# A change to a kernel

A Trainium2 kernel in Tile for eight cores. Each change is traced through the code before it is run; then its result is given, and at the end why.

## The inputs

From the reference program:

~~~python
kernel_name = 'mk_xattn_ffn_d2_seqx_r4_a006cb'
~~~

The reference program's inputs, by name, type and shape, before any split over the cores:

~~~text
x: bfloat16 [4, 512, 512]
ctx_1024: bfloat16 [4, 512, 256]
fside_BxSx2_0: bfloat16 [4, 512, 2]
L0_xattn_Wq: bfloat16 [128, 256]
L0_xattn_bq: bfloat16 [128]
L0_xattn_Wk: bfloat16 [128, 256]
L0_xattn_bk: bfloat16 [128]
L0_ffn_gate_w: bfloat16 [8, 512]
L0_ffn_gate_proj: bfloat16 [8, 352, 512]
L0_ffn_up_proj: bfloat16 [8, 352, 512]
L0_ffn_down_proj: bfloat16 [8, 512, 352]
L1_xattn_Wq: bfloat16 [512, 512]
L1_xattn_Wkv: bfloat16 [256, 1024]
L1_xattn_Wout: bfloat16 [512, 512]
L1_xattn_bout: bfloat16 [512]
L1_ffn_Wg: bfloat16 [1408, 512]
L1_ffn_Wu: bfloat16 [1408, 512]
L1_ffn_Wd: bfloat16 [512, 1408]
L1_ffn_Wr: bfloat16 [8, 512]
L1_ffn_Ag: bfloat16 [8, 16, 512]
L1_ffn_Bg: bfloat16 [8, 1408, 16]
L1_ffn_Au: bfloat16 [8, 16, 512]
L1_ffn_Bu: bfloat16 [8, 1408, 16]
L1_ffn_Ad: bfloat16 [8, 16, 1408]
L1_ffn_Bd: bfloat16 [8, 512, 16]
~~~

## The kernel

This version passes the check below.

~~~python
import numpy as np
import concourse.bass as bass
from concourse import mybir
BF = mybir.dt.bfloat16
FH = mybir.dt.float16
F32 = mybir.dt.float32
U32 = mybir.dt.uint32
A = mybir.AluOpType
AF = mybir.ActivationFunctionType
X = mybir.AxisListType.X
EPS = 1e-5
CORES = [list(range(8))]
FO = (0, 128, 224)
def input_shard_spec():
    return {
        "x": (("core_a", "core_b"), "hbm", None),
        "ctx_1024": (("core_a", "core_b"), None, None),
        "fside_BxSx2_0": (("core_a", "core_b"), None, None),
    }
def _const_table():
    f = 10000.0 ** (-np.arange(4, dtype=np.float64) / 4)
    fk = np.tile(np.concatenate([f, f]), (128, 1))
    iota8 = np.tile(np.arange(8), (128, 1))
    rows = (np.arange(128) >= 32).astype(np.float32)[:, None]
    return np.concatenate([fk, iota8, rows, np.eye(128)], axis=1).astype(np.float32)
def kernel(tc, ins, outs):
    nc = tc.nc
    V, S, G, T, D = nc.vector, nc.scalar, nc.gpsimd, nc.tensor, nc.sync
    from contextlib import ExitStack
    es = ExitStack()
    with es:
        cst = es.enter_context(tc.sbuf_pool(name="cst", bufs=1))
        wrk = es.enter_context(tc.sbuf_pool(name="wrk", bufs=2))
        ps = es.enter_context(tc.psum_pool(name="ps", bufs=1))
        es0 = ExitStack()
        w0w = es0.enter_context(tc.sbuf_pool(name="w0w", bufs=1))
        def ct(shape, dt, name):
            return cst.tile(shape, dt, name=name)
        PB = {"s": 3, "gu": 2, "acc": 1, "aacc": 1, "av": 1}
        def bank(tag, name, shape=None, dt=F32):
            return ps.tile(shape or [128, 512], dt, name=name, tag=tag, bufs=PB[tag])
        RB = {"pe": 6, "rp": 2, "l12": 2, "l3": 2, "l4": 2}
        def r1k(name, tag, dt=FH, shape=None):
            return wrk.tile(shape or [128, 512], dt, name=name, tag=tag, bufs=RB[tag])
        TB = {"lT12": 4, "lT3": 2, "lT4": 4}
        xt = [ct([128, 512], BF, f"xt{t}") for t in range(2)]
        tab = ct([128, 145], F32, "tab")
        bqk = ct([128, 2], BF, "bqk")
        pos = ct([128, 6, 2], BF, "pos")
        ctxT = ct([128, 2, 512], BF, "ctxT")
        wq0 = ct([128, 2, 128], BF, "wq0")
        wk0 = ct([128, 2, 128], BF, "wk0")
        tab_d = nc.inline_tensor(_const_table(), name="tabc")
        mhalf = ct([128, 1], F32, "mhalf")
        warm = ct([128, 1], F32, "warm")
        fk = ct([128, 2, 4], F32, "fk")
        V.memset(mhalf[:], -0.5)
        for h in range(4):
            V.memset(fk[:, :, h : h + 1], float(10000.0 ** (-h / 4)))
        S.dma_start(out=xt[0][:], in_=ins["x"][0, 0:128, :])
        S.dma_start(out=pos[:, 0:4, :], in_=ins["fside_BxSx2_0"][0].rearrange("(j p) c -> p j c", p=128))
        S.dma_start(out=xt[1][:], in_=ins["x"][0, 128:256, :])
        S.dma_start(out=bqk[:, 0:1], in_=ins["L0_xattn_bq"].rearrange("(p o) -> p o", o=1))
        S.dma_start(out=bqk[:, 1:2], in_=ins["L0_xattn_bk"].rearrange("(p o) -> p o", o=1))
        S.dma_start(out=tab[:], in_=tab_d[:, :])
        S.activation(out=warm[:], in_=mhalf[:], func=AF.Sin)
        D.dma_start(out=ctxT[:], in_=ins["ctx_1024"][0], transpose=True)
        D.dma_start(out=wq0[:], in_=ins["L0_xattn_Wq"][:, :], transpose=True)
        D.dma_start(out=wk0[:], in_=ins["L0_xattn_Wk"][:, :], transpose=True)
        pid = G.partition_id()
        half = (pid % 2) * 256
        with nc.allow_non_contiguous_dma(reason="four-byte rows"):
            G.dma_start(
                out=pos[:, 4:6, :],
                in_=ins["fside_BxSx2_0"][0, bass.ds(half, 256), :].rearrange("(t p) c -> p t c", p=128),
            )
        iota8 = tab[:, 8:16]
        rowm = tab[:, 16:17]
        identF = tab[:, 17:145]
        rw = ct([16, 512], BF, "rw")
        wkv = wrk.tile([128, 2, 1024], BF, name="wkv", tag="wkvo", bufs=1)
        D.dma_start(out=rw[0:8, :], in_=ins["L0_ffn_gate_w"][:, :])
        D.dma_start(out=rw[8:16, :], in_=ins["L1_ffn_Wr"][:, :])
        D.dma_start(out=wkv[:], in_=ins["L1_xattn_Wkv"].rearrange("(k p) n -> p k n", p=128))
        gpf = ins["L0_ffn_gate_proj"].rearrange("e f d -> (e f) d")
        upf = ins["L0_ffn_up_proj"].rearrange("e f d -> (e f) d")
        dnf = ins["L0_ffn_down_proj"].rearrange("e d f -> (e d) f")
        gT, uT, d01, d2 = [], [], [], []
        wqn = ct([128, 4, 512], BF, "wqn")
        boutb = ct([128, 512], BF, "boutb")
        bnat = [
            cst.tile([128, 8, 176], BF, name="bgn"),
            cst.tile([128, 8, 176], BF, name="bun"),
            cst.tile([128, 8, 64], BF, name="bdn"),
        ]
        for c in range(4):
            r = slice(c * 704, (c + 1) * 704)
            q = slice(c * 1024, (c + 1) * 1024)
            gT.append(w0w.tile([128, 4, 704], BF, name=f"gT{c}"))
            uT.append(w0w.tile([128, 4, 704], BF, name=f"uT{c}"))
            d01.append(w0w.tile([128, 2, 1024], BF, name=f"d01_{c}"))
            d2.append(w0w.tile([128, 1, 1024], BF, name=f"d2_{c}"))
            D.dma_start(out=gT[c][:], in_=gpf[r, :], transpose=True)
            D.dma_start(out=uT[c][:], in_=upf[r, :], transpose=True)
            D.dma_start(out=d01[c][:], in_=dnf[q, 0:256], transpose=True)
            D.dma_start(out=d2[c][:], in_=dnf[q, 224:352], transpose=True)
        D.dma_start(out=wqn[:], in_=ins["L1_xattn_Wq"].rearrange("(k p) n -> p k n", p=128))
        D.dma_start(
            out=boutb[:], in_=ins["L1_xattn_bout"].rearrange("(o n) -> o n", o=1).to_broadcast([128, 512])
        )
        D.dma_start(out=bnat[0][:], in_=ins["L1_ffn_Bg"].rearrange("e (p a) r -> p e (a r)", a=11))
        D.dma_start(out=bnat[1][:], in_=ins["L1_ffn_Bu"].rearrange("e (p a) r -> p e (a r)", a=11))
        D.dma_start(out=bnat[2][:], in_=ins["L1_ffn_Bd"].rearrange("e (p a) r -> p e (a r)", a=4))
        identH = ct([128, 128], FH, "identH")
        identB = ct([128, 128], BF, "identB")
        ang = ct([128, 2, 6, 8], F32, "ang")
        kk1 = ct([128, 2, 6, 8], F32, "kk1")
        sc = ct([128, 2, 6, 8], F32, "sc")
        C16 = ct([128, 6, 8, 2], F32, "C16")
        nS8 = ct([128, 6, 8], F32, "nS8")
        S8 = sc[:, 1]
        def rope_tables():
            V.tensor_tensor(
                out=ang[:, 1].rearrange("p j (c h) -> p j c h", c=2),
                in0=pos[:].unsqueeze(3).to_broadcast([128, 6, 2, 4]),
                in1=fk[:].unsqueeze(1).to_broadcast([128, 6, 2, 4]),
                op=A.mult,
            )
            V.tensor_scalar_add(ang[:, 0], ang[:, 1], float(np.pi / 2))
            MAGIC = 12582912.0
            V.tensor_scalar(
                out=kk1[:], in0=ang[:], scalar1=float(1 / (2 * np.pi)), scalar2=MAGIC, op0=A.mult, op1=A.add
            )
            V.tensor_scalar(
                out=kk1[:], in0=kk1[:], scalar1=MAGIC, scalar2=float(-2 * np.pi), op0=A.subtract, op1=A.mult
            )
            V.tensor_tensor(out=kk1[:], in0=kk1[:], in1=ang[:], op=A.add)
            S.activation(out=sc[:], in_=kk1[:], func=AF.Sin)
            S.activation(out=warm[:], in_=mhalf[:], func=AF.Exp)
            G.tensor_copy(C16[:], sc[:, 0].unsqueeze(3).to_broadcast([128, 6, 8, 2]))
            G.tensor_scalar(out=nS8[:], in0=sc[:, 1], scalar1=-1.0, scalar2=None, op0=A.mult)
        def ln_stats(src, nm):
            st = wrk.tile([128, 6], F32, name="st_" + nm, tag="st_" + nm, bufs=1)
            mv = wrk.tile([128, 2], F32, name="mv_" + nm, tag="mv_" + nm, bufs=1)
            ve = wrk.tile([128, 1], F32, name="ve_" + nm, tag="ve_" + nm, bufs=1)
            rs = wrk.tile([128, 1], F32, name="rs_" + nm, tag="rs_" + nm, bufs=1)
            V.bn_stats(out=st[:], in_=src)
            V.bn_aggr(out=mv[:], in_=st[:])
            V.tensor_scalar_add(ve[:], mv[:, 1:2], EPS)
            G.tensor_tensor(out=rs[:], in0=ve[:], in1=mhalf[:], op=A.pow)
            return mv, rs
        def ln_apply(src, dst, stats):
            mv, rs = stats
            V.tensor_scalar(out=dst, in0=src, scalar1=mv[:, 0:1], scalar2=rs[:], op0=A.subtract, op1=A.mult)
        def layernorm(src, dst, nm):
            ln_apply(src, dst, ln_stats(src, nm))
        def top2(lg, nm):
            t8 = wrk.tile([128, 8], F32, name="t8" + nm, tag="t8" + nm[0])
            ix = wrk.tile([128, 8], U32, name="ix" + nm, tag="ix" + nm[0])
            ixf = wrk.tile([128, 2], F32, name="ixf" + nm, tag="ixf" + nm[0])
            oh = wrk.tile([128, 2, 8], F32, name="oh" + nm, tag="oh" + nm[0])
            V.max(out=t8[:], in_=lg)
            V.max_index(out=ix[:], in_max=t8[:], in_values=lg)
            V.tensor_copy(ixf[:], ix[:, 0:2])
            for s in range(2):
                V.tensor_scalar(out=oh[:, s, :], in0=iota8, scalar1=ixf[:, s : s + 1], scalar2=None, op0=A.is_equal)
            return t8, oh
        def transposed(src, nm, tag, eng, ltag):
            p = bank(tag, "tp" + nm, [128, 4, 128], FH)
            for k in range(4):
                T.transpose(p[:, k, :], src[:, k * 128 : (k + 1) * 128], identH[:])
            dst = wrk.tile([128, 4, 128], FH, name="lT" + nm, tag=ltag, bufs=TB[ltag])
            if eng is S:
                S.copy(dst[:], p[:])
            else:
                V.tensor_copy(dst[:], p[:])
            return dst
        gates = {}
        def gate_act(pg, F, tanh, key):
            g = gates[key] = wrk.tile([128, 2, 128], FH, name="ga", tag="ga", bufs=6)
            S.activation(
                out=g[:, 0:F], in_=pg[:, 0, 0:F], func=AF.Tanh if tanh else AF.Silu, scale=0.5 if tanh else 1.0
            )
        def gate_mul(pg, F, tanh, key):
            g = gates.pop(key)
            if tanh:
                V.scalar_tensor_tensor(
                    out=g[:, 0:F], in0=g[:, 0:F], scalar=1.0, in1=pg[:, 0, 0:F], op0=A.add, op1=A.mult
                )
            return g
        xr = [ct([128, 512], F32, f"xr{t}") for t in range(2)]
        l2T, twB, twZ = [], [], []
        TANH = {(0, 0): False, (0, 1): True, (1, 0): True, (1, 1): False}
        def router0(t):
            p = bank("gu", "rt", [128, 8])
            for k in range(4):
                T.matmul(p[:], lhsT=l2T[t][:, k, :], rhs=rwT[:, k, 0:8], start=k == 0, stop=k == 3)
            yield
            lg = wrk.tile([128, 8], F32, name="lg", tag="lg")
            V.tensor_copy(lg[:], p[:])
            t8, oh = top2(lg[:], f"r{t}")
            c = 0.25 if TANH[0, t] else 0.5
            w2 = wrk.tile([128, 2], F32, name="w2", tag="w2")
            ee = wrk.tile([128, 1], F32, name="ee", tag="ee")
            V.tensor_tensor(out=ee[:], in0=t8[:, 0:1], in1=t8[:, 1:2], op=A.subtract)
            S.activation(out=ee[:], in_=ee[:], func=AF.Tanh, scale=0.5)
            for k, sg in ((0, c), (1, -c)):
                V.tensor_scalar(out=w2[:, k : k + 1], in0=ee[:], scalar1=sg, scalar2=c, op0=A.mult, op1=A.add)
            tw = wrk.tile([128, 8], F32, name="tw", tag="tw")
            twh = wrk.tile([128, 8], FH, name="twh", tag="twh")
            V.tensor_scalar(out=tw[:], in0=oh[:, 0, :], scalar1=w2[:, 0:1], scalar2=None, op0=A.mult)
            V.scalar_tensor_tensor(out=twh[:], in0=oh[:, 1, :], scalar=w2[:, 1:2], in1=tw[:], op0=A.mult, op1=A.add)
            yield
            yield
            yield
            twB.append(ct([128, 8, 128], FH, f"twB{t}"))
            twZ.append(ct([128, 8, 128], FH, f"twZ{t}"))
            for e4 in range(2):
                p = bank("gu", "twb", [128, 4, 128])
                for ei in range(4):
                    e = e4 * 4 + ei
                    T.matmul(
                        p[:, ei, :],
                        lhsT=twh[:, e : e + 1].to_broadcast([128, 128]),
                        rhs=identH[:],
                        start=True,
                        stop=True,
                    )
                S.copy(twB[t][:, e4 * 4 : e4 * 4 + 4, :], p[:])
            V.tensor_scalar(out=twZ[t][:], in0=twB[t][:], scalar1=rowm, scalar2=None, op0=A.mult)
        Kx = ct([128, 8, 512], FH, "Kx")
        Vx = ct([128, 4, 32, 17], BF, "Vx")
        Qz = [ct([128, 8, 4, 128], FH, f"Qz{t}") for t in range(2)]
        krx = [ct([128, 32, 32], FH, f"krx{j}") for j in range(2)]
        qrx = [ct([128, 32, 32], FH, f"qrx{t}") for t in range(2)]
        def rope_steps(p, j, dst):
            ra = r1k("ra", "rp")
            rb = r1k("rb", "rp")
            V.tensor_tensor(
                out=ra[:].rearrange("p (h d) -> p h d", h=32),
                in0=p[:].rearrange("p (h d) -> p h d", h=32),
                in1=C16[:, j].rearrange("p a b -> p (a b)").unsqueeze(1).to_broadcast([128, 32, 16]),
                op=A.mult,
            )
            yield
            pv = p[:].rearrange("p (h d two) -> p h d two", h=32, two=2)
            rv = rb[:].rearrange("p (h d two) -> p h d two", h=32, two=2)
            for o, s in ((0, nS8[:, j]), (1, S8[:, j])):
                V.tensor_tensor(
                    out=rv[:, :, :, o], in0=pv[:, :, :, 1 - o], in1=s.unsqueeze(1).to_broadcast([128, 32, 8]), op=A.mult
                )
            yield
            V.tensor_tensor(
                out=dst[:, :, 0:16],
                in0=ra[:].rearrange("p (h d) -> p h d", h=32),
                in1=rb[:].rearrange("p (h d) -> p h d", h=32),
                op=A.add,
            )
            yield
        def clear_keys():
            G.memset(Vx[:, :, :, 16:17], 1.0)
            for j in range(2):
                G.memset(krx[j][:, :, 17:32], 0.0)
                G.memset(krx[j][:, :, 16:17], 1.0)
        def clear_queries():
            for t in range(2):
                tc.keep_in_program_order(G.memset(qrx[t][:, :, 16:32], 0.0))
                for g in range(8):
                    tc.keep_in_program_order(G.memset(Qz[t][:, g], 0.0))
        def vals(j):
            p = bank("av", "vv")
            for c in range(2):
                T.matmul(
                    p[:],
                    lhsT=ctxT[:, c, j * 128 : (j + 1) * 128],
                    rhs=wkv[:, c, 512:1024],
                    start=c == 0,
                    stop=c == 1,
                )
            S.copy(Vx[:, j, :, 0:16], p[:].rearrange("p (h d) -> p h d", h=32))
        kps = {}
        def keys_mm(j):
            p = kps[j] = bank("aacc", "kk")
            for c in range(2):
                T.matmul(
                    p[:],
                    lhsT=ctxT[:, c, j * 128 : (j + 1) * 128],
                    rhs=wkv[:, c, 0:512],
                    start=c == 0,
                    stop=c == 1,
                )
        def keys_t(j):
            p = bank("av", "kxp", [128, 8, 128], FH)
            for g in range(8):
                T.transpose(
                    p[:, g, :], krx[j % 2][:, 4 * g : 4 * g + 4, :].rearrange("p h u -> p (h u)"), identH[:]
                )
            S.copy(Kx[:, :, j * 128 : (j + 1) * 128], p[:])
        bgT = ct([128, 1408], BF, "bgT")
        buT = ct([128, 1408], BF, "buT")
        bdT = ct([128, 512], BF, "bdT")
        def lora_b():
            srts = {}
            def sort(n_):
                src, na = bnat[n_], NA[n_]
                srts[n_] = wrk.tile([128, 11, 128], BF, name="srt", tag="srt", bufs=2)
                tc.keep_in_program_order(
                    G.tensor_copy(
                        srts[n_][:, 0:na, :].rearrange("p a (e r) -> p a e r", e=8),
                        src[:].rearrange("p e (a r) -> p a e r", a=na),
                    )
                )
            NA = (11, 11, 4)
            sort(0)
            sort(1)
            yield
            for n_, dst in enumerate((bgT, buT, bdT)):
                na = NA[n_]
                dv = dst[:].rearrange("p (q a) -> p a q", a=na)
                for a0 in range(0, na, 4):
                    an = min(4, na - a0)
                    p = bank("aacc", "bt", [128, 4, 128], BF)
                    for a in range(an):
                        T.transpose(p[:, a, :], srts[n_][:, a0 + a, :], identB[:])
                    yield
                    S.copy(dv[:, a0 : a0 + an, :], p[:, 0:an, :])
                if n_ == 0:
                    sort(2)
        GROUPS0, last_mm = [], [None]
        for e in range(0, 8, 2):
            GROUPS0 += [[(e, 0), (e, 1)], [(e + 1, 0), (e + 1, 1)], [(e, 2), (e + 1, 2)]]
        def ffn0(t, tags):
            acc = bank("acc", f"acc0_{t}")
            N = len(GROUPS0)
            pgs, hws = {}, {}
            n = 0
            for k in range(N + 2):
                if k < N:
                    pg = pgs[k] = bank(tags[k % len(tags)], "gu0", [128, 2, 2, 128])
                    for gi, w in ((0, gT), (1, uT)):
                        for fi, (e, c) in enumerate(GROUPS0[k]):
                            f0 = (e % 2) * 352 + FO[c]
                            for d in range(4):
                                T.matmul(
                                    pg[:, gi, fi, :],
                                    lhsT=w[e // 2][:, d, f0 : f0 + 128],
                                    rhs=l2T[t][:, d, :],
                                    start=d == 0,
                                    stop=d == 3,
                                )
                        if gi == 1:
                            gate_act(pg, 2, TANH[0, t], ("f0", t, k))
                        yield
                if 1 <= k <= N:
                    i = k - 1
                    sg = gate_mul(pgs[i], 2, TANH[0, t], ("f0", t, i))
                    e0, c0_ = GROUPS0[i][0]
                    hu = wrk.tile([128, 2, 128], FH, name="hu", tag="hu", bufs=3)
                    twv = (
                        twZ[t][:, e0 : e0 + 2, :]
                        if c0_ == 2
                        else twB[t][:, e0 : e0 + 1, :].to_broadcast([128, 2, 128])
                    )
                    V.tensor_tensor(out=hu[:], in0=pgs[i][:, 1], in1=twv, op=A.mult)
                    hws[i] = wrk.tile([128, 2, 128], BF, name="hw", tag="hw", bufs=4)
                    V.tensor_tensor(out=hws[i][:], in0=sg[:], in1=hu[:], op=A.mult)
                if k >= 2:
                    i = k - 2
                    for fi, (e, c) in enumerate(GROUPS0[i]):
                        q, o = e // 2, (e % 2) * 512
                        w = d01[q][:, c, o : o + 512] if c < 2 else d2[q][:, 0, o : o + 512]
                        T.matmul(acc[:], lhsT=hws[i][:, fi, :], rhs=w, start=n == 0, stop=n == 23)
                        n += 1
                yield
            V.tensor_tensor(out=xr[t][:], in0=acc[:], in1=xr[t][:], op=A.add)
        ans = {}
        def att_prep(t, prep):
            l3 = r1k(f"l3_{t}", "l3")
            st = ln_stats(xr[t][:], f"c{t}")
            yield
            yield
            yield
            ln_apply(xr[t][:], l3[:], st)
            G.tensor_tensor(out=xr[t][:], in0=xr[t][:], in1=boutb[:], op=A.add)
            yield
            p = bank(prep, f"tpc{t}", [128, 4, 128], FH)
            for k in range(4):
                T.transpose(p[:, k, :], l3[:, k * 128 : (k + 1) * 128], identH[:])
            yield
            l3T = wrk.tile([128, 4, 128], FH, name=f"lTc{t}", tag="lT3", bufs=2)
            V.tensor_copy(l3T[:], p[:])
            yield
            p = bank(prep, "qq")
            for d in range(4):
                T.matmul(p[:], lhsT=l3T[:, d, :], rhs=wqn[:, d, :], start=d == 0, stop=d == 3)
            yield
            yield
            yield
            yield from rope_steps(p, 4 + t, qrx[t])
            p = bank(prep, "qxp", [128, 8, 128], FH)
            for g in range(8):
                T.transpose(p[:, g, :], qrx[t][:, 4 * g : 4 * g + 4, :].rearrange("p h u -> p (h u)"), identH[:])
            yield
            yield
            for gh in range(2):
                for i in range(4):
                    r = slice(32 * i, 32 * i + 32)
                    gs = slice(gh * 4, gh * 4 + 4)
                    V.tensor_copy(Qz[t][r, gs, i, :], p[r, gs])
                    if i % 2:
                        yield
        def att_units(t):
            an = ans[t] = r1k(f"an{t}", "l3")
            anv = an[:].rearrange("p (h d) -> p h d", h=32)
            pes, avs = {}, {}
            def values(u):
                g, j = u // 4, u % 4
                if u % 16 == 0:
                    avs[g // 4] = bank("av", f"av{t}", [128, 16, 17])
                av, pe = avs[g // 4], pes.pop(u)
                for i in range(4):
                    h = 4 * g + i
                    T.matmul(
                        av[:, h % 16, :],
                        lhsT=pe[:, i * 128 : (i + 1) * 128],
                        rhs=Vx[:, j, h, :],
                        start=(h % 16 == 0 and j == 0),
                        stop=j == 3,
                        skip_group_check=True,
                    )
                if u % 16 == 15:
                    gh = u // 16
                    rd = wrk.tile([128, 16], F32, name="rd", tag="rd")
                    V.reciprocal(out=rd[:], in_=av[:, :, 16])
                    V.tensor_tensor(
                        out=anv[:, gh * 16 : gh * 16 + 16, :],
                        in0=av[:, :, 0:16],
                        in1=rd[:].unsqueeze(2).to_broadcast([128, 16, 16]),
                        op=A.mult,
                    )
            for u in range(32):
                g, j = u // 4, u % 4
                p = bank("s", "S")
                T.matmul(
                    p[:],
                    lhsT=Kx[:, g, j * 128 : (j + 1) * 128],
                    rhs=Qz[t][:, g].rearrange("p i q -> p (i q)"),
                    start=True,
                    stop=True,
                )
                pes[u] = r1k("pe", "pe", BF)
                S.activation(out=pes[u][:], in_=p[:], func=AF.Exp, scale=0.25)
                if u >= 2:
                    values(u - 2)
                yield
            values(30)
            values(31)
        def att_end(t):
            an = ans[t]
            p = bank("av", f"tpn{t}", [128, 4, 128], FH)
            for k in range(4):
                T.transpose(p[:, k, :], an[:, k * 128 : (k + 1) * 128], identH[:])
            yield
            anT = wrk.tile([128, 4, 128], FH, name=f"lTn{t}", tag="lT3", bufs=2)
            V.tensor_copy(anT[:], p[:])
            yield
            p = bank("av", "po")
            for d in range(4):
                T.matmul(p[:], lhsT=anT[:, d, :], rhs=wout[:, d, :], start=d == 0, stop=d == 3)
            yield
            yield
            V.tensor_tensor(out=xr[t][:], in0=p[:], in1=xr[t][:], op=A.add)
            yield
        GROUPS1 = [(0, 1), (2, 3), (4, 5), (6, 7), (8, 9), (10,)]
        l4Ts, mTs, xas = {}, {}, {}
        def ffn1_prep(t, prep):
            l4 = r1k(f"l4_{t}", "l4")
            st = ln_stats(xr[t][:], f"d{t}")
            yield
            yield
            yield
            ln_apply(xr[t][:], l4[:], st)
            yield
            p = bank(prep, f"tpd{t}", [128, 4, 128], FH)
            for k in range(4):
                T.transpose(p[:, k, :], l4[:, k * 128 : (k + 1) * 128], identH[:])
            yield
            l4T = l4Ts[t] = wrk.tile([128, 4, 128], FH, name=f"lTd{t}", tag="lT4", bufs=4)
            V.tensor_copy(l4T[:], p[:])
            yield
        def ffn1_route(t, prep):
            l4T = l4Ts[t]
            p = bank(prep, "rt1", [128, 8])
            for k in range(4):
                T.matmul(p[:], lhsT=l4T[:, k, :], rhs=rwT[:, k, 8:16], start=k == 0, stop=k == 3)
            yield
            lg = wrk.tile([128, 8], F32, name="lg1", tag="lg1")
            V.tensor_copy(lg[:], p[:])
            nm = wrk.tile([128, 1], F32, name="nm", tag="nm")
            ex = wrk.tile([128, 8], F32, name="ex", tag="ex")
            sx = wrk.tile([128, 1], F32, name="sx", tag="sx")
            pr = wrk.tile([128, 2], F32, name="pr", tag="pr")
            mk = wrk.tile([128, 4, 8], FH, name="mk", tag="mk")
            t8, oh = top2(lg[:], f"s{t}")
            V.tensor_scalar_mul(nm[:], t8[:, 0:1], -1.0 if TANH[1, t] else -0.5)
            V.tensor_copy(mk[:, 0, :], oh[:, 0, :])
            V.tensor_tensor(out=mk[:, 1, :], in0=oh[:, 1, :], in1=oh[:, 0, :], op=A.subtract)
            yield
            yield
            yield
            mx16 = r1k("mx16", "l4", shape=[128, 4, 8, 16])
            V.tensor_copy(mx16[:, 0:2], mk[:, 0:2].unsqueeze(3).to_broadcast([128, 2, 8, 16]))
            yield
            p = bank(prep, "mkp", [128, 4, 128], FH)
            for s in range(2):
                T.transpose(p[:, s, :], mx16[:, s].rearrange("p e r -> p (e r)"), identH[:])
            yield
            mT = mTs[t] = wrk.tile([128, 4, 128], FH, name="mT", tag="lT4", bufs=4)
            V.tensor_copy(mT[:, 0:2], p[:, 0:2])
            xa = xas[t] = wrk.tile([128, 2, 2, 128], FH, name="xa", tag="xa")
            px = bank(prep, "xap", [128, 2, 128]) if prep != "aacc" else bank("acc", "xap", [128, 2, 128])
            for gi, w in ((0, agT), (1, auT)):
                for d in range(4):
                    T.matmul(px[:, gi, :], lhsT=w[:, d, :], rhs=l4T[:, d, :], start=d == 0, stop=d == 3)
            yield
            for s in range(2):
                V.scalar_tensor_tensor(
                    out=xa[:, :, s, :],
                    in0=px[:],
                    scalar=2.0,
                    in1=mT[:, s : s + 1, :].to_broadcast([128, 2, 128]),
                    op0=A.mult,
                    op1=A.mult,
                )
            yield
            if TANH[1, t]:
                S.activation(out=ex[:], in_=t8[:], func=AF.Exp, bias=nm[:], scale=1.0, accum_out=sx[:])
                yield
                yield
            else:
                S.activation(out=ex[:], in_=t8[:], func=AF.Tanh, bias=nm[:], scale=0.5)
                yield
                yield
                e2 = wrk.tile([128, 8], F32, name="e2", tag="e2")
                V.tensor_scalar(out=e2[:], in0=ex[:], scalar1=-1.0, scalar2=1.0, op0=A.mult, op1=A.add)
                V.reciprocal(out=e2[:], in_=e2[:])
                V.scalar_tensor_tensor(out=ex[:], in0=ex[:], scalar=1.0, in1=e2[:], op0=A.add, op1=A.mult)
                V.tensor_reduce(out=sx[:], in_=ex[:], axis=X, op=A.add)
            V.reciprocal(out=sx[:], in_=sx[:])
            V.tensor_scalar(out=pr[:], in0=ex[:, 0:2], scalar1=sx[:], scalar2=2.0, op0=A.mult, op1=A.mult)
            for s in range(2):
                V.tensor_scalar(
                    out=mk[:, 2 + s, :], in0=oh[:, s, :], scalar1=pr[:, s : s + 1], scalar2=None, op0=A.mult
                )
            V.tensor_copy(mx16[:, 2:4], mk[:, 2:4].unsqueeze(3).to_broadcast([128, 2, 8, 16]))
            yield
            yield
            yield
            yield
            p = bank(prep, "mkp2", [128, 4, 128], FH)
            for s in range(2):
                T.transpose(p[:, s, :], mx16[:, 2 + s].rearrange("p e r -> p (e r)"), identH[:])
            yield
            V.tensor_copy(mT[:, 2:4], p[:, 0:2])
            yield
        def ffn1(t, tags, ob, acct, aacct, lag, ntanh):
            l4T = l4Ts[t]
            N = len(GROUPS1)
            gus, hbs, hss = {}, {}, {}
            accs = []
            def open_acc():
                accs.append(bank(acct, f"acc1_{t}"))
                accs.append(bank(aacct, f"aacc{t}", [128, 2, 128]))
            def base(g):
                fs = GROUPS1[g]
                pg = gus[g] = bank(tags[g % len(tags)], "gu1", [128, 2, 2, 128])
                first = True
                for gi, w in ((0, WgT), (1, WuT)):
                    for fi, f in enumerate(fs):
                        for d in range(4):
                            T.matmul(
                                pg[:, gi, fi, :],
                                lhsT=w[:, d, f * 128 : (f + 1) * 128],
                                rhs=l4T[:, d, :],
                                start=first,
                                stop=True,
                                skip_group_check=True,
                            )
                            first = False
                hbs[g] = wrk.tile([128, 2, 128], BF, name="hb", tag="hb", bufs=6)
                hss[g] = wrk.tile([128, 2, 2, 128], BF, name="hs", tag="hs", bufs=6)
                gate_act(pg, len(fs), g < ntanh, ("f1", t, g, 0))
            def lora(g, s):
                xa = xas[t]
                for gi, w in ((0, bgT), (1, buT)):
                    for fi, f in enumerate(GROUPS1[g]):
                        T.matmul(
                            gus[g][:, gi, fi, :],
                            lhsT=w[:, f * 128 : (f + 1) * 128],
                            rhs=xa[:, gi, s, :],
                            start=False,
                            stop=True,
                            skip_group_check=True,
                        )
                gate_act(gus[g], len(GROUPS1[g]), g < ntanh, ("f1", t, g, 1 + s))
            def mul(g, k):
                F = len(GROUPS1[g])
                a = gate_mul(gus[g], F, g < ntanh, ("f1", t, g, k))
                dst = hbs[g][:, 0:F] if k == 0 else hss[g][:, 0:F, k - 1, :]
                V.scalar_tensor_tensor(
                    out=dst,
                    in0=a[:, 0:F],
                    scalar=2.0 if ntanh and g >= ntanh else 1.0,
                    in1=gus[g][:, 1, 0:F],
                    op0=A.mult,
                    op1=A.mult,
                )
            def down(g):
                if not accs:
                    open_acc()
                for fi, f in enumerate(GROUPS1[g]):
                    T.matmul(
                        accs[0][:],
                        lhsT=hbs[g][:, fi, :],
                        rhs=WdT[:, f, :],
                        start=f == 0,
                        stop=False,
                        skip_group_check=True,
                    )
                    T.matmul(
                        accs[1][:].rearrange("p s t -> p (s t)"),
                        lhsT=adT[:, f, :],
                        rhs=hss[g][:, fi].rearrange("p s t -> p (s t)"),
                        start=f == 0,
                        stop=f == 10,
                        skip_group_check=True,
                    )
            ok = lambda g: 0 <= g < N
            if lag == 1:
                for g in range(N + 2):
                    if ok(g - 1):
                        mul(g - 1, 1)
                    if ok(g):
                        base(g)
                    yield
                    if ok(g - 1):
                        lora(g - 1, 1)
                    if ok(g):
                        mul(g, 0)
                    yield
                    if ok(g - 2):
                        down(g - 2)
                    if ok(g):
                        lora(g, 0)
                    if ok(g - 1):
                        mul(g - 1, 2)
                    yield
            else:
                for g in range(N + 4):
                    if ok(g):
                        base(g)
                    yield
                    if ok(g - 2):
                        lora(g - 2, 0)
                    if ok(g - 3):
                        lora(g - 3, 1)
                    yield
                    if ok(g - 4):
                        down(g - 4)
                    if ok(g):
                        mul(g, 0)
                    if ok(g - 2):
                        mul(g - 2, 1)
                    if ok(g - 3):
                        mul(g - 3, 2)
                    yield
            acc, aacc = accs
            dm = wrk.tile([128, 2, 128], BF, name="dm", tag="dm")
            V.tensor_tensor(out=dm[:], in0=aacc[:], in1=mTs[t][:, 2:4, :], op=A.mult)
            yield
            for s in range(2):
                T.matmul(acc[:], lhsT=dm[:, s, :], rhs=bdT[:], start=False, stop=s == 1, skip_group_check=True)
            yield
            V.scalar_tensor_tensor(
                out=ob, in0=acc[:], scalar=0.5 if ntanh else 1.0, in1=xr[t][:], op0=A.mult, op1=A.add
            )
        def run(*gens, until=None):
            live = [[g, n, 0] for g, n in gens]
            while live:
                k = min(live, key=lambda v: (v[2] + 1) / v[1])
                try:
                    next(k[0])
                    k[2] += 1
                except StopIteration:
                    live.remove(k)
                    if k[0] is until:
                        return
        def chain(*gs):
            for g in gs:
                yield from g
        WgT = WuT = agT = auT = WdT = adT = every = wout = None
        def late_out():
            nonlocal wout
            wout = wrk.tile([128, 4, 512], BF, name="wout", tag="wkvo", bufs=1)
            D.dma_start(out=wout[:], in_=ins["L1_xattn_Wout"].rearrange("(k p) n -> p k n", p=128))
        def late_weights():
            nonlocal WgT, WuT, agT, auT, WdT, adT, every
            es0.close()
            late = es.enter_context(tc.sbuf_pool(name="late", bufs=1, reuse_waits="tile"))
            WgT = late.tile([128, 4, 1408], BF, name="WgT")
            WuT = late.tile([128, 4, 1408], BF, name="WuT")
            agT = late.tile([128, 4, 128], BF, name="agT")
            auT = late.tile([128, 4, 128], BF, name="auT")
            WdT = late.tile([128, 11, 512], BF, name="WdT")
            adT = late.tile([128, 11, 128], BF, name="adT")
            every = [late.tile([128, 8, 512], BF, name=f"every{t}") for t in range(2)]
            D.dma_start(out=agT[:], in_=ins["L1_ffn_Ag"].rearrange("e r d -> (e r) d"), transpose=True)
            D.dma_start(out=auT[:], in_=ins["L1_ffn_Au"].rearrange("e r d -> (e r) d"), transpose=True)
            D.dma_start(out=WgT[:], in_=ins["L1_ffn_Wg"][:, :], transpose=True)
            D.dma_start(out=WuT[:], in_=ins["L1_ffn_Wu"][:, :], transpose=True)
            D.dma_start(out=WdT[:], in_=ins["L1_ffn_Wd"][:, :], transpose=True)
            D.dma_start(out=adT[:], in_=ins["L1_ffn_Ad"].rearrange("e r d -> (e r) d"), transpose=True)
        def gather(t, ob):
            with tc.collective(replica_groups=CORES, shared_outs=[every[t][:]], sems=1) as cc:
                (recv,) = cc.sems
                cc.remote_dma_broadcast_einops(every[t][:], ob, remote_sem=recv, repeat="R p f -> S p R f")
                cc.wait_inc(recv, 16, acquire=[every[t][:]])
            with tc.If(nc.sync.partition_id() == 0):
                D.dma_start(
                    out=outs[0].rearrange("b (h t p) d -> t p (b h) d", h=2, t=2)[t], in_=every[t][:]
                )
        ob = [ct([128, 512], BF, f"ob{t}") for t in range(2)]
        ET = mybir.EngineType
        l1T = []
        attT = ct([128, 4, 512], FH, "attT")
        rwT = ct([128, 4, 16], BF, "rwT")
        bqkf = ct([128, 2], F32, "bqkf")
        qT = ct([128, 512], FH, "qT")
        kT = ct([128, 512], FH, "kT")
        with tc.manual_schedule(engines={ET.PE, ET.Activation, ET.DVE}):
            clear_keys()
            sa = [ln_stats(xt[0][:], "a0")]
            rope_tables()
            sa.append(ln_stats(xt[1][:], "a1"))
            clear_queries()
            V.tensor_copy(bqkf[:], bqk[:])
            V.tensor_copy(identB[:], identF)
            V.tensor_copy(identH[:], identF)
            l1 = [r1k(f"l1_{t}", "l12") for t in range(2)]
            ln_apply(xt[0][:], l1[0][:], sa[0])
            for w, b, dst in ((wq0, 0, qT), (wk0, 1, kT)):
                p = bank("gu", "qk")
                for c in range(2):
                    T.matmul(p[:], lhsT=w[:, c, :], rhs=ctxT[:, c, :], start=c == 0, stop=c == 1)
                if b == 0:
                    V.tensor_scalar(out=dst[:], in0=p[:], scalar1=bqkf[:, 0:1], scalar2=None, op0=A.add)
                else:
                    S.activation(out=dst[:], in_=p[:], func=AF.Identity, bias=bqkf[:, 1:2], scale=1.0)
            ln_apply(xt[1][:], l1[1][:], sa[1])
            p = bank("av", "rwp", [128, 4, 16], BF)
            for k in range(4):
                T.transpose(p[:, k, :], rw[:, k * 128 : (k + 1) * 128], identB[0:16, 0:16])
            V.tensor_copy(rwT[:], p[:])
            l1T.append(transposed(l1[0], "a0", "gu", S, "lT12"))
            P0, dg, sums, mxs = [], [], [], []
            def energy(i):
                p = bank("s", "en")
                T.matmul(p[:], lhsT=qT[:, i * 128 : (i + 1) * 128], rhs=kT[:], start=True, stop=True)
                mx = wrk.tile([128, 1], F32, name="mx", tag="mx", bufs=4)
                V.tensor_reduce(out=mx[:], in_=p[:], axis=X, op=A.max, negate=True)
                P0.append(r1k(f"P0_{i}", "pe"))
                sums.append(wrk.tile([128, 1], F32, name="ss", tag="ss", bufs=4))
                S.activation(out=P0[i][:], in_=p[:], func=AF.Exp, bias=mx[:], scale=1.0, accum_out=sums[i][:])
            def diag(i):
                V.reciprocal(out=sums[i][:], in_=sums[i][:])
                dg.append(ct([128, 128], FH, f"dg{i}"))
                V.tensor_scalar(out=dg[i][:], in0=identH[:], scalar1=sums[i][:], scalar2=None, op0=A.mult)
            energy(0)
            energy(1)
            l1T.append(transposed(l1[1], "a1", "gu", S, "lT12"))
            energy(2)
            vals(0)
            diag(0)
            energy(3)
            vals(1)
            diag(1)
            keys_mm(0)
            diag(2)
            diag(3)
            for j in range(4):
                p = bank("s", "at")
                for i in range(4):
                    T.matmul(
                        p[:, i * 128 : (i + 1) * 128],
                        lhsT=P0[i][:, j * 128 : (j + 1) * 128],
                        rhs=dg[i][:],
                        start=True,
                        stop=True,
                    )
                if j % 2 == 0:
                    S.copy(attT[:, j, :], p[:])
                else:
                    V.tensor_copy(attT[:, j, :], p[:])
            xm = []
            for t in range(2):
                xm.append(bank("acc" if t == 0 else "gu", "xm"))
                for j in range(4):
                    T.matmul(xm[t][:], lhsT=l1T[t][:, j, :], rhs=attT[:, j, :], start=j == 0, stop=j == 3)
            vals(2)
            l2 = [r1k(f"l2_{t}", "l12") for t in range(2)]
            V.tensor_tensor(out=xr[0][:], in0=xm[0][:], in1=xt[0][:], op=A.add)
            sb0 = ln_stats(xr[0][:], "b0")
            V.tensor_tensor(out=xr[1][:], in0=xm[1][:], in1=xt[1][:], op=A.add)
            ln_apply(xr[0][:], l2[0][:], sb0)
            vals(3)
            l2T.append(transposed(l2[0], "b0", "gu", S, "lT12"))
            r0, f00 = router0(0), ffn0(0, ["s"])
            next(r0)
            next(f00)
            next(f00)
            sb1 = ln_stats(xr[1][:], "b1")
            next(r0)
            next(f00)
            next(f00)
            ln_apply(xr[1][:], l2[1][:], sb1)
            for _ in r0:
                pass
            def l0_rest():
                l2T.append(transposed(l2[1], "b1", "gu", S, "lT12"))
                yield
                yield from rope_steps(kps[0], 0, krx[0])
                yield
                keys_t(0)
                yield
                keys_mm(1)
                yield
                yield from router0(1)
                for j in range(1, 4):
                    yield
                    yield from rope_steps(kps[j], j, krx[j % 2])
                    yield
                    keys_t(j)
                    if j < 3:
                        keys_mm(j + 1)
                    yield
            rest = l0_rest()
            run((f00, 33), (rest, 33), until=f00)
            for _ in rest:
                pass
            late_out()
            p0, f01, lb = att_prep(0, "av"), ffn0(1, ["gu"]), lora_b()
            run((p0, 20), (f01, 20), (lb, 1), until=p0)
            u0 = att_units(0)
            run((u0, 12), (f01, 19), (lb, 7), until=f01)
            p1 = att_prep(1, "gu")
            run((u0, 20), (p1, 20), until=u0)
            late_weights()
            u1, e0 = att_units(1), chain(att_end(0), ffn1_prep(0, "aacc"))
            run((p1, 3), (e0, 5), until=p1)
            for _ in lb:
                pass
            run((u1, 14), (e0, 14), until=e0)
            f10 = ffn1(0, ["gu"], ob[0][:], "acc", "aacc", 1, 3)
            next(f10)
            r0 = ffn1_route(0, "aacc")
            run((u1, 8), (r0, 12), until=r0)
            run((u1, 8), (f10, 8), until=u1)
            e1 = chain(att_end(1), ffn1_prep(1, "av"))
            run((e1, 14), (f10, 18), until=e1)
            f11 = ffn1(1, ["gu", "s"], ob[1][:], "s", "av", 2, 0)
            r1 = ffn1_route(1, "av")
            next(f11)
            run((r1, 14), (f10, 9), (f11, 5), until=r1)
            for _ in f10:
                pass
            gather(0, ob[0][:])
            for _ in f11:
                pass
        gather(1, ob[1][:])
~~~

## The check

Each version is built for the chip and then run in the instruction-level simulator with its race detector on. The run must end, and the outputs must be finite and agree with the reference within bounds. A version can fail by a data race, a semaphore race, a deadlock, NaN or inf, wrong values, a read of memory that it has not written, or a refusal by the build. The simulator fills memory that was never written with NaN and refuses most reads of bytes that still belong to an earlier tile. Tile gives a tile its slot at its first write; tiles of one tag take their slots in the order in which the code first writes them, while other ready work may be reordered; a deadlock over slots is found when the kernel is built.

## Change 1, to the kernel above

~~~diff
--- before.py
+++ after.py
@@ -190,7 +190,7 @@
             return g
         xr = [ct([128, 512], F32, f"xr{t}") for t in range(2)]
         l2T, twB, twZ = [], [], []
-        TANH = {(0, 0): False, (0, 1): True, (1, 0): True, (1, 1): False}
+        TANH = {(0, 0): False, (0, 1): True, (1, 0): False, (1, 1): False}
         def router0(t):
             p = bank("gu", "rt", [128, 8])
             for k in range(4):
@@ -324,6 +324,8 @@
                         T.transpose(p[:, a, :], srts[n_][:, a0 + a, :], identB[:])
                     yield
                     S.copy(dv[:, a0 : a0 + an, :], p[:, 0:an, :])
+                    yield
+                    yield
                 if n_ == 0:
                     sort(2)
         GROUPS0, last_mm = [], [None]
@@ -377,10 +379,10 @@
         def att_prep(t, prep):
             l3 = r1k(f"l3_{t}", "l3")
             st = ln_stats(xr[t][:], f"c{t}")
-            yield
-            yield
-            yield
+            for _ in range(5):
+                yield
             ln_apply(xr[t][:], l3[:], st)
+            yield
             G.tensor_tensor(out=xr[t][:], in0=xr[t][:], in1=boutb[:], op=A.add)
             yield
             p = bank(prep, f"tpc{t}", [128, 4, 128], FH)
@@ -406,7 +408,10 @@
                 for i in range(4):
                     r = slice(32 * i, 32 * i + 32)
                     gs = slice(gh * 4, gh * 4 + 4)
-                    V.tensor_copy(Qz[t][r, gs, i, :], p[r, gs])
+                    if t == 0 and i % 2:
+                        S.copy(Qz[t][r, gs, i, :], p[r, gs])
+                    else:
+                        V.tensor_copy(Qz[t][r, gs, i, :], p[r, gs])
                     if i % 2:
                         yield
         def att_units(t):
@@ -656,23 +661,23 @@
                         mul(g - 1, 2)
                     yield
             else:
-                for g in range(N + 4):
+                for g in range(N + 5):
                     if ok(g):
                         base(g)
                     yield
-                    if ok(g - 2):
-                        lora(g - 2, 0)
                     if ok(g - 3):
-                        lora(g - 3, 1)
-                    yield
+                        lora(g - 3, 0)
                     if ok(g - 4):
-                        down(g - 4)
+                        lora(g - 4, 1)
+                    yield
+                    if ok(g - 5):
+                        down(g - 5)
                     if ok(g):
                         mul(g, 0)
-                    if ok(g - 2):
-                        mul(g - 2, 1)
                     if ok(g - 3):
-                        mul(g - 3, 2)
+                        mul(g - 3, 1)
+                    if ok(g - 4):
+                        mul(g - 4, 2)
                     yield
             acc, aacc = accs
             dm = wrk.tile([128, 2, 128], BF, name="dm", tag="dm")
@@ -777,14 +782,13 @@
                 V.tensor_scalar(out=dg[i][:], in0=identH[:], scalar1=sums[i][:], scalar2=None, op0=A.mult)
             energy(0)
             energy(1)
-            l1T.append(transposed(l1[1], "a1", "gu", S, "lT12"))
             energy(2)
-            vals(0)
             diag(0)
             energy(3)
-            vals(1)
             diag(1)
+            l1T.append(transposed(l1[1], "a1", "gu", S, "lT12"))
             keys_mm(0)
+            vals(0)
             diag(2)
             diag(3)
             for j in range(4):
@@ -806,6 +810,7 @@
                 xm.append(bank("acc" if t == 0 else "gu", "xm"))
                 for j in range(4):
                     T.matmul(xm[t][:], lhsT=l1T[t][:, j, :], rhs=attT[:, j, :], start=j == 0, stop=j == 3)
+            vals(1)
             vals(2)
             l2 = [r1k(f"l2_{t}", "l12") for t in range(2)]
             V.tensor_tensor(out=xr[0][:], in0=xm[0][:], in1=xt[0][:], op=A.add)
@@ -849,31 +854,28 @@
                 pass
             late_out()
             p0, f01, lb = att_prep(0, "av"), ffn0(1, ["gu"]), lora_b()
-            run((p0, 20), (f01, 20), (lb, 1), until=p0)
+            run((p0, 23), (f01, 22), (lb, 1), until=p0)
             u0 = att_units(0)
-            run((u0, 12), (f01, 19), (lb, 7), until=f01)
+            run((u0, 12), (f01, 17), (lb, 14), until=f01)
             p1 = att_prep(1, "gu")
-            run((u0, 20), (p1, 20), until=u0)
+            run((u0, 20), (p1, 22), (lb, 20), until=u0)
             late_weights()
-            u1, e0 = att_units(1), chain(att_end(0), ffn1_prep(0, "aacc"))
+            u1 = att_units(1)
+            e0 = chain(att_end(0), ffn1_prep(0, "aacc"), ffn1_route(0, "aacc"))
             run((p1, 3), (e0, 5), until=p1)
             for _ in lb:
                 pass
-            run((u1, 14), (e0, 14), until=e0)
-            f10 = ffn1(0, ["gu"], ob[0][:], "acc", "aacc", 1, 3)
-            next(f10)
-            r0 = ffn1_route(0, "aacc")
-            run((u1, 8), (r0, 12), until=r0)
-            run((u1, 8), (f10, 8), until=u1)
+            run((u1, 32), (e0, 28), until=u1)
+            for _ in e0:
+                pass
+            f10 = ffn1(0, ["gu", "s", "gu", "s", "s"], ob[0][:], "acc", "aacc", 2, 0)
             e1 = chain(att_end(1), ffn1_prep(1, "av"))
-            run((e1, 14), (f10, 18), until=e1)
-            f11 = ffn1(1, ["gu", "s"], ob[1][:], "s", "av", 2, 0)
+            run((e1, 14), (f10, 17), until=e1)
+            f11 = ffn1(1, ["s", "gu", "s", "s", "gu"], ob[1][:], "acc", "aacc", 2, 0)
             r1 = ffn1_route(1, "av")
-            next(f11)
-            run((r1, 14), (f10, 9), (f11, 5), until=r1)
-            for _ in f10:
-                pass
+            run((r1, 20), (f10, 17), until=f10)
             gather(0, ob[0][:])
+            run((r1, 10), (f11, 9), until=r1)
             for _ in f11:
                 pass
         gather(1, ob[1][:])
~~~

### Trace

1. The hunks, in order.
   - `TANH[1, 0]` becomes False, which changes the route softmax for half 0.
   - `lora_b` gains two yields after each `S.copy` out of the `aacc` bank.
   - `att_prep` gets five yields before `ln_apply` and one after it. For t=0 and odd i, the copies into `Qz[0]` move to ScalarE.
   - The lag-2 branch of `ffn1` runs N+5 trips: lora 0 at g-3, lora 1 at g-4, down at g-5. It touches the `gu`/`s` banks and tags `ga`, `hb`, `hs`.
   - The prologue moves `transposed(l1[1])`, `vals(0)` and `vals(1)`, with banks `gu` and `av`.
   - The driver changes its run weights. `ffn1_route(0)` joins `e0`; both `ffn1` calls use lag 2, ntanh 0, five-entry tag lists and `acc`/`aacc`; `f11` starts after `gather(0)`.

2. Softmax for t=0. Now `nm` is -0.5·t8[0] and `ex` = tanh(0.5·t8 + nm), which is tanh of half the nonpositive difference. Then `e2` = 1/(1-tanh) and `ex` = (1+tanh)/(1-tanh) = exp(difference). Could the divisor reach zero? The argument is at most 0, so 1-tanh lies in [1, 2]. A tanh of -1 gives 0, and the maximum gives 1. `sx` is written by `V.tensor_reduce`. With `ntanh=0`, `gate_act` uses Silu, `mul` scales by 1.0 and the final scale is 1.0. The factors agree.

3. `lora_b` yields. Each `bt` bank is written by the transposes and read by `S.copy` before the next `bank("aacc")` in trace order. The count is 1 + 7 chunks × 3 = 22 yields. `sort(2)` needs the slot of `srts[0]`, whose transposes are all earlier. The order is sound, provided no other `aacc` user intervenes (step 6).

4. ScalarE copies into `Qz[0]`. For i=1, `Qz[0][32:64, gs, 1, :]` takes `p[32:64, gs]`; both are [32, 4, 128] fp16. Partition starts are 32 and 96, in dim 0. The Trainium skill's PSUM page lets ScalarE read PSUM in any dtype at element alignment, and the destination is SBUF. Can V (i=0) and S (i=1) collide in the bank? Their quadrants differ, which that page measured as clean, and Tile serializes two engines on one bank as well. The zeroing `G.memset` of `Qz` is a tracked earlier write. Closed.

5. Run weights, first two. `att_prep` now has 5+1+1+1+1+3+3+2+4 = 21 yields; `ffn0` has 12·3+2 = 38. In the (p0,23),(f01,22),(lb,1) run, p0 ends on key 22/23 = 0.957. f01 takes 21 steps (21/22 = 0.9545) and lb takes none. In the (u0,12),(f01,17),(lb,14) run, f01 has 17 yields left and ends at 18/17 = 1.059; u0 takes 12 and lb 14. u0 first writes its `av` bank after p0 is done with `av`.

6. Third run, (u0,20),(p1,22),(lb,20). u0 ends at 21/20 = 1.05. p1 ends at 22/22 = 1.0. lb has 8 yields left and ends at 9/20. So p1 and lb both finish before `e0` can take `aacc`. Tag `l3` holds two slots: `l3_1` is written at key 6/22 = 0.273 and `an0` at u=17, key 6/20 = 0.3. `an0` reuses the slot of `l3_0`, long since read.

7. Can `att_end(0)` and `u1` lock on the single `av` slot? `run((p1,3),(e0,5))` takes e0 at 0.2, then p1 at 0.333, which is exhausted and returns. e0 has done one step (`tpn`). In `run((u1,32),(e0,28))` the keys are u1 0.031, e0 0.036, u1 0.0625, e0 0.071, u1 0.094. Thus u1's third step, which calls `values(0)` and writes `av`, comes after e0's third step, which issues the `po` matmuls. Had it come before, PE would hold `av` until `values(15)` and stop.

8. `values(0)` still waits for the V add that reads `po`, in e0's fifth step. That add precedes every V instruction of u1, which has none before u=17. It needs only `po` and `xr[0]`, so it can run while PE waits. No cycle forms.

9. All of e0: 5 + 6 + 16 = 27 yields, one of them already taken, against 28 steps allowed before u1 ends at 33/32. It ends inside the run. After `att_end(0)` its banks are `aacc` and, for `xap`, `acc`; f01's accumulator was read earlier. The generator bodies in `chain` start lazily, so `l4Ts[0]` exists and `agT` was assigned by `late_weights()`. The `lT4` tiles number four in four slots.

10. `ffn1` pipeline, group 0: base and mul 0 at trip 0, lora 0 and mul 1 at trip 3, lora 1 and mul 2 at trip 4, down at trip 5. Each product reads `gus` before the next lora adds to it. Group 5: base at 5, mul 2 at 9, down at 10, and range(11) ends at 10. Accumulation in `aacc` stops at f=10. Trips 3 and 4 add at most three `ga` tiles, all consumed in that trip, against six slots.

11. Banks for f10: groups 0, 2, 5 in `gu` and 1, 3, 4 in `s`. Group 5's base at trip 5 needs group 0's `gu` slot, last read by mul 2 at trip 4. For f11: groups 0, 2, 3, 5 in `s` and 1, 4 in `gu`. Group 5 again needs group 0's slot, free after trip 4. `hb` and `hs` have six slots for six groups, so f11's first reuse follows f10's `down`.

12. Tail. e1 has 11 yields and ends at 12/14; f10 has made 14 of its 35 steps. Then f10 ends at 22/17 = 1.29 while r1 ends at 17/20, so r1 is finished before `gather(0)`. e1 and r1 use only `av`; f10 holds `gu`, `s`, `acc`, `aacc`. The next run calls exhausted r1 first (0.1 < 0.111) and returns, and `for _ in f11` does all the work. f11 opens `acc`/`aacc` at its trip 5, after f10's last read. The gathers' own text is unchanged, and `ob[0]` is complete before its send.

13. Prologue. `vals(1)` and `vals(2)` share one `av` slot: PE waits for `S.copy` of `vals(1)`, which follows only earlier S work. `l1T[1]` exists before the `xm` loop. All of `Vx` is written before u0. `l2` reuses `l12` slots whose transposes precede it. Closed.

14. Weighing. No fault was found. The riskiest new access is u1's `av` bank beside `att_end(0)`; it is closed by the order 2/28 < 3/32, which puts the `po` matmuls ahead of `values(0)`. The five-bank rotation with lag 3 and 4 comes next, closed by mul 2 at trip 4. The forecast is that this version passes.

Verdict before the run: it passes the check (chance of passing: 90 in 100).

### Result

The version passed the check.

## Why change 1 passed

A near version deadlocked:

~~~text
concourse.bass_interp.DeadlockException: Deadlock detected!
Tile gu1_2093 (needed by I-2094, InstMatmult from kernel.py::586) is waiting for a slot of tag 'gu' of pool 'ps' (bufs=2); all of that tag's slots are held by gu1_1970, gu1_2027.
If the tiles on a line above must be live at the same time, raise bufs= for their tag or give some of them another tag.
Core 0, ins I-2095, InstMatmult from kernel.py::586 deadlocked waiting for instruction I-2094, InstMatmult from kernel.py::586 to start in instruction I-2095
Core 0, ins I-2096, InstMatmult from kernel.py::586 deadlocked waiting for instruction I-2095, InstMatmult from kernel.py::586 to start in instruction I-2096
[cut]
~~~

From that version to this one:

~~~diff
--- before.py
+++ after.py
@@ -869,8 +869,8 @@
             for _ in e0:
                 pass
-            f10 = ffn1(0, ["gu", "s"], ob[0][:], "acc", "aacc", 2, 0)
+            f10 = ffn1(0, ["gu", "s", "gu", "s", "s"], ob[0][:], "acc", "aacc", 2, 0)
             e1 = chain(att_end(1), ffn1_prep(1, "av"))
             run((e1, 14), (f10, 17), until=e1)
-            f11 = ffn1(1, ["gu", "s"], ob[1][:], "acc", "aacc", 2, 0)
+            f11 = ffn1(1, ["s", "gu", "s", "s", "gu"], ob[1][:], "acc", "aacc", 2, 0)
             r1 = ffn1_route(1, "av")
             run((r1, 20), (f10, 17), until=f10)
~~~

The tightest place is PE's issue order against the two `gu` slots. In the lag-2 branch, `base(g)` opens a trip, and `lora(g - 4, 1)` with `mul(g - 4, 2)` follow. Group 0's bank is therefore live through trip 4.

With `["gu", "s"]`, groups 0, 2 and 4 use `gu`. `base(4)` needs group 0's slot at the start of trip 4, while `lora(0, 1)`, which must precede the slot's last read, stands behind it on PE, an engine inside `tc.manual_schedule`. The message fits: `gu1_2093` waits, with the slots held by `gu1_1970` and `gu1_2027`. These are likely groups 4, 0 and 2 of `f10`; the message does not name the groups.

`["gu", "s", "gu", "s", "s"]` gives groups 0, 2, 5 to `gu` and 1, 3, 4 to the three `s` slots. `base(5)` comes after `mul(0, 2)` of trip 4. In `f11`, `s` takes 0, 2, 3, 5, and group 5 again reuses group 0's slot, one trip after its last read; `gu` takes only 1 and 4.

The starting kernel's `f11` kept `["gu", "s"]` safely because `lora(g - 3, 1)` and `mul(g - 3, 2)` ended group 0 in trip 3. The rule comes from the code and the message: neither a slot's last reader nor a matmul which that reader needs may be queued behind the slot's next writer.

On a chip. No chip run of this version is shown, and a pass in the simulator leaves that open.

The trace in hindsight. Step 11 decided it. It places `base(5)` after "mul 2 at trip 4" for both tag lists, exactly the distance the near version lacked. Step 10 supplies the trip numbers. The recounts hold: 21 yields in `att_prep`, 38 in `ffn0`, 22 in `lora_b`, 27 in `e0`, 35 in `f10`.

Step 14 ranked the `av` order first and the five-entry rotation second; the near run shows that the rotation was a real break point. The pass settles in the simulator the `av` order of steps 7 and 8, the ScalarE copies of step 4 and the prologue order of step 13. An `av` order with `values(0)` ahead of `po` was not run.

When a software pipeline on an in-order engine gains lag, list for each PSUM tag which group reuses which slot, and check that the old group's last matmul is issued before the new group's first matmul, and that its last read is not queued behind anything that needs that new matmul, including their order inside one trip.
